# A change to a kernel

A Trainium2 kernel in Tile for eight cores. Each change is traced through the code before it is run; then its result is given, and at the end why.

## The inputs

From the reference program:

~~~python
kernel_name = 'mk_xattn_seq_d2_seqx_r2_84c247'
~~~

The reference program's inputs, by name, type and shape, before any split over the cores:

~~~text
x: bfloat16 [8, 224, 512]
ctx_1024: bfloat16 [8, 750, 512]
L0_xattn_W_qkv: bfloat16 [1536, 512]
L0_xattn_b_qkv: bfloat16 [1536]
L0_xattn_W_o: bfloat16 [512, 512]
L0_xattn_b_o: bfloat16 [512]
L0_xattn_ln_gamma: bfloat16 [512]
L0_xattn_ln_beta: bfloat16 [512]
L1_xattn_Wq: bfloat16 [512, 512]
L1_xattn_bq: bfloat16 [512]
L1_xattn_Wk: bfloat16 [512, 512]
L1_xattn_bk: bfloat16 [512]
L1_xattn_Wv: bfloat16 [512, 512]
L1_xattn_bv: bfloat16 [512]
L1_xattn_Wo: bfloat16 [512, 512]
L1_xattn_bo: bfloat16 [512]
L1_xattn_gamma: bfloat16 [512]
L1_xattn_beta: bfloat16 [512]
~~~

## The kernel

This version passes the check below.

~~~python
import concourse.tile as tile
import concourse.bass as bass
from concourse import mybir
from concourse.libnrt import PhysicalAddress
from concourse.masks import make_identity
from concourse.replica_groups import get_dma_mask_from_physical, logical_to_physical_core_id
def input_shard_spec():
    a = ("core_a", "core_b", "hbm")
    return {"x": (a, None, None), "ctx_1024": (a, None, None)}
KVN = [128, 128, 128, 128, 128, 110]
HALVES = [(0, 128), (128, 96)]
GROUPS = [(0, 1, 4, 5), (2, 3, 6, 7), (8, 9, 12, 13), (10, 11, 14, 15)]
SCALE = 1.0 / (32.0 ** 0.5)
def kernel(tc, ins, outs):
    nc = tc.nc
    bf = mybir.dt.bfloat16
    f32 = mybir.dt.float32
    AF = mybir.ActivationFunctionType
    ALU = mybir.AluOpType
    out = outs[0]
    import contextlib
    with contextlib.ExitStack() as es:
        sb = es.enter_context(tc.tile_pool(name="sbp", bufs=1))
        wk = es.enter_context(tc.tile_pool(name="wkp", bufs=2))
        ps_s = es.enter_context(tc.tile_pool(name="ps_s", bufs=2, space=bass.MemoryType.PSUM))
        ps_a = es.enter_context(tc.tile_pool(name="ps_a", bufs=1, space=bass.MemoryType.PSUM))
        ps_c = es.enter_context(tc.tile_pool(name="ps_c", bufs=1, space=bass.MemoryType.PSUM))
        ps_m = es.enter_context(tc.tile_pool(name="ps_m", bufs=2, space=bass.MemoryType.PSUM))
        ident = sb.tile([128, 128], bf, name="ident")
        make_identity(nc, ident[:])
        mhalf = sb.tile([128, 1], f32, name="mhalf")
        nc.gpsimd.memset(mhalf[:], -0.5)
        ctx_n = sb.tile([128, 6, 512], bf, name="ctx_n")
        x_n = sb.tile([128, 2, 512], bf, name="x_n")
        cx = ins["ctx_1024"]
        qkv = ins["L0_xattn_W_qkv"]
        c5 = cx[0, 0:640, :].rearrange("(k p) d -> p k d", p=128)
        wkn = sb.tile([128, 2, 512], bf, name="wkn")
        wqn = sb.tile([128, 2, 512], bf, name="wqn")
        wk_src = qkv[512:1024, :].rearrange("(t p) i -> p t i", p=128)
        wq_src = qkv[0:512, :].rearrange("(t p) i -> p t i", p=128)
        nc.sync.dma_start(out=wkn[:, 0, :], in_=wk_src[:, 0, :])
        nc.sync.dma_start(out=ctx_n[:, 0:2, :], in_=c5[:, 0:2, :])
        nc.sync.dma_start(out=ctx_n[:, 2:4, :], in_=c5[:, 2:4, :])
        nc.sync.dma_start(out=wqn[:, 0, :], in_=wq_src[:, 0, :])
        nc.sync.dma_start(out=x_n[:, 0, :], in_=ins["x"][0, 0:128, :])
        nc.sync.dma_start(out=ctx_n[:, 4, :], in_=c5[:, 4, :])
        nc.sync.dma_start(out=ctx_n[:110, 5, :], in_=cx[0, 640:750, :])
        nc.sync.dma_start(out=wkn[:, 1, :], in_=wk_src[:, 1, :])
        nc.sync.dma_start(out=x_n[:96, 1, :], in_=ins["x"][0, 128:224, :])
        nc.sync.dma_start(out=wqn[:, 1, :], in_=wq_src[:, 1, :])
        biasA_n = sb.tile([12, 128], bf, name="biasA_n")
        biasB_n = sb.tile([20, 128], bf, name="biasB_n")
        def row(ap):
            return ap.rearrange("(t p) -> t p", p=128)
        nc.gpsimd.dma_start(out=biasA_n[:], in_=row(ins["L0_xattn_b_qkv"][:]))
        for i, nm in enumerate(["L1_xattn_bq", "L1_xattn_bk", "L0_xattn_ln_gamma", "L0_xattn_ln_beta", "L1_xattn_bv"]):
            nc.gpsimd.dma_start(out=biasB_n[4 * i:4 * i + 4, :], in_=row(ins[nm][:]))
        BQ = [0, 12]
        BK = [4, 16]
        G0, B0 = 20, 24
        BV = [8, 28]
        WT = {}
        def loadw(nm, ap):
            t = sb.tile([128, 4, 512], bf, name="wt_" + nm)
            nc.sync.dma_start_transpose(out=t[:], in_=ap)
            WT[nm] = t
        WT["k0"] = sb.tile([128, 4, 512], bf, name="wt_k0")
        WT["q0"] = sb.tile([128, 4, 512], bf, name="wt_q0")
        def bcast(nm, ap, eng=None):
            t = sb.tile([128, 512], bf, name=nm)
            (eng or nc.sync).dma_start(out=t[:], in_=ap.partition_broadcast(128))
            return t
        loadw("v0", qkv[1024:1536, :])
        nc.sync.dma_start_transpose(out=WT["k0"][:, :, 256:512], in_=qkv[768:1024, :])
        nc.sync.dma_start_transpose(out=WT["q0"][:, :, 256:512], in_=qkv[256:512, :])
        loadw("k1", ins["L1_xattn_Wk"][:, :])
        loadw("o0", ins["L0_xattn_W_o"][:, :])
        bob = [bcast("bob0", ins["L0_xattn_b_o"][:])]
        loadw("q1", ins["L1_xattn_Wq"][:, :])
        loadw("v1", ins["L1_xattn_Wv"][:, :])
        bob.append(bcast("bob1", ins["L1_xattn_bo"][:]))
        gb0 = bcast("gb0", ins["L0_xattn_ln_gamma"][:])
        bb0 = bcast("bb0", ins["L0_xattn_ln_beta"][:])
        loadw("o1", ins["L1_xattn_Wo"][:, :])
        gb1 = bcast("gb1", ins["L1_xattn_gamma"][:])
        bb1 = bcast("bb1", ins["L1_xattn_beta"][:])
        P = []
        for i in range(24):
            t = sb.tile([128, 2, 4, 128], bf, name=f"P{i}")
            if i >= 12:
                nc.gpsimd.memset(t[:, :, :, 96:128], 0.0)
            P.append(t)
        pcount = [0]
        ctxT = sb.tile([128, 4, 768], bf, name="ctxT")
        xT = sb.tile([128, 4, 224], bf, name="xT")
        x1T = sb.tile([128, 4, 224], bf, name="x1T")
        biasT = sb.tile([128, 32], f32, name="biasT")
        KT = [sb.tile([128, 4, 768], bf, name=f"KT{l}") for l in range(2)]
        QT = [sb.tile([128, 4, 224], bf, name=f"QT{l}") for l in range(2)]
        V = [sb.tile([128, 6, 16, 33], bf, name=f"V{l}") for l in range(2)]
        for l in range(2):
            nc.gpsimd.memset(KT[l][:, :, 750:768], 0.0)
            nc.gpsimd.memset(V[l][:, :, :, 32:33], 1.0)
        def T(dst_ps, src, n):
            nc.tensor.transpose(dst_ps, src, ident[:n, :n])
        TAGS = {"m": ps_m, "s": ps_s, "c": ps_c, "av": ps_a}
        def pro_ps(tag):
            return TAGS[tag].tile([128, 4, 128], bf, name="ptr", tag=tag)
        def evac(dst, src, eng):
            if eng == 0:
                nc.vector.tensor_copy(dst, src)
            else:
                nc.scalar.copy(dst, src)
        def tr_ctx(k, eng, tag):
            n = KVN[k]
            pt = pro_ps(tag)
            for j in range(4):
                T(pt[:, j, :n], ctx_n[:n, k, j * 128:(j + 1) * 128], n)
            evac(ctxT[:, :, k * 128:k * 128 + n], pt[:, :, :n], eng)
        def tr_x(hf, eng, tag):
            q0, qn = HALVES[hf]
            pt = pro_ps(tag)
            for j in range(4):
                T(pt[:, j, :qn], x_n[:qn, hf, j * 128:(j + 1) * 128], qn)
            evac(xT[:, :, q0:q0 + qn], pt[:, :, :qn], eng)
        def tr_w(nm, src, t, eng, tag):
            pt = pro_ps(tag)
            for j in range(4):
                T(pt[:, j, :], src[:, t, j * 128:(j + 1) * 128], 128)
            evac(WT[nm][:, :, t * 128:(t + 1) * 128], pt[:], eng)
        def tr_bias(src, n, off, tag="c"):
            pt = TAGS[tag].tile([128, 20], bf, name="ptb", tag=tag)
            T(pt[:, :n], src[:, :], n)
            nc.vector.tensor_copy(biasT[:, off:off + n], pt[:, :n])
        KC = [(0, 512), (512, 238)]
        KC = [(0, 512), (512, 238), (0, 256), (256, 256)]
        def kproj(l, t, c, act=False):
            c0, cn = KC[c]
            pk = ps_m.tile([128, 512], f32, name="pk", tag="m")
            for j in range(4):
                nc.tensor.matmul(pk[:, :cn], WT[f"k{l}"][:, j, t * 128:(t + 1) * 128],
                                 ctxT[:, j, c0:c0 + cn], start=(j == 0), stop=(j == 3))
            bias = biasT[:, BK[l] + t:BK[l] + t + 1]
            if act:
                nc.scalar.activation(KT[l][:, t, c0:c0 + cn], pk[:, :cn], AF.Identity, bias=bias)
            else:
                nc.vector.tensor_scalar(KT[l][:, t, c0:c0 + cn], pk[:, :cn], bias, None, op0=ALU.add)
        def vproj(l, k, act=False):
            n = KVN[k]
            pv = ps_m.tile([128, 16, 32], f32, name="pv", tag="m")
            for j in range(4):
                nc.tensor.matmul(pv[:n], ctxT[:, j, k * 128:k * 128 + n], WT[f"v{l}"][:, j, :],
                                 start=(j == 0), stop=(j == 3))
            if act:
                nc.scalar.copy(V[l][:n, k, :, 0:32], pv[:n])
            else:
                nc.vector.tensor_copy(V[l][:n, k, :, 0:32], pv[:n])
        def qproj0(t, q0=0, q1=224, tag="c"):
            pq = TAGS[tag].tile([128, 224], f32, name="pq", tag=tag)
            for j in range(4):
                nc.tensor.matmul(pq[:, :q1 - q0], WT["q0"][:, j, t * 128:(t + 1) * 128], xT[:, j, q0:q1],
                                 start=(j == 0), stop=(j == 3))
            nc.vector.tensor_scalar(QT[0][:, t, q0:q1], pq[:, :q1 - q0], biasT[:, BQ[0] + t:BQ[0] + t + 1], None, op0=ALU.add)
        def qproj1(hf):
            q0, qn = HALVES[hf]
            pq = ps_c.tile([128, 4, 128], f32, name="pq1", tag="c")
            for t in range(4):
                for j in range(4):
                    nc.tensor.matmul(pq[:, t, :qn], WT["q1"][:, j, t * 128:(t + 1) * 128],
                                     x1T[:, j, q0:q0 + qn], start=(j == 0), stop=(j == 3))
            nc.vector.tensor_tensor(QT[1][:, :, q0:q0 + qn], pq[:, :, :qn],
                                    biasT[:, BQ[1]:BQ[1] + 4].unsqueeze(2).to_broadcast([128, 4, qn]), op=ALU.add)
        dens = sb.tile([128, 2, 2, 2, 8], f32, name="dens")
        res = {}
        pows = {}
        xr = {}
        ctxT_o = {(l, hf): sb.tile([128, 4, 128], bf, name=f"co{l}{hf}") for l in range(2) for hf in range(2)}
        STEPS = [(l, hf, sg, kind) for l in range(2) for hf in range(2) for sg in range(2) for kind in (0, 2, 1)]
        loc = {}
        def scores(i, parts):
            l, hf, sg, kind = STEPS[i]
            q0, qn = HALVES[hf]
            ss = {p: ps_s.tile([128, 2, 4, 128], f32, name=f"s{p}", tag="s") for p in parts}
            pp = {p: P[(2 * i + p) % len(P)] for p in parts}
            if kind < 2:
                seq = [(2 * sg + kind, k, k) for k in range(4)]
            else:
                seq = [(2 * sg + r, 4 + e, 2 * r + e) for r in range(2) for e in range(2)]
            for t, k, slot in seq:
                for g in range(4):
                    p = g // 2
                    if p not in parts:
                        continue
                    nc.tensor.matmul(ss[p][:, g % 2, slot, :qn], KT[l][32 * g:32 * g + 32, t, k * 128:(k + 1) * 128],
                                     QT[l][32 * g:32 * g + 32, t, q0:q0 + qn], start=True, stop=True,
                                     tile_position=(32 * g, 0))
                    loc[l, hf, 4 * t + g, k] = (pp[p], g % 2, slot)
            for p in parts:
                nc.scalar.activation(pp[p][:, :, :, :qn], ss[p][:, :, :, :qn], AF.Exp, scale=SCALE)
        avt = {}
        KORD = [[0, 1, 2, 3, 4, 5], [4, 5, 0, 1, 2, 3]]
        def av_part(l, hf, t, first, last, tag="av"):
            if first:
                avt[l, hf] = TAGS[tag].tile([128, 8, 33], f32, name="av", tag=tag)
            av = avt[l, hf]
            for h in range(4 * t, 4 * t + 4):
                for i, k in enumerate(KORD[t % 2]):
                    p, b, slot = loc[l, hf, h, k]
                    n = KVN[k]
                    nc.tensor.matmul(av[:, h % 8, :], p[:n, b, slot, :], V[l][:n, k, h, :], start=(i == 0), stop=(i == 5))
            if last:
                q0, qn = HALVES[hf]
                a = 0 if t % 2 == 0 or not first else 4
                z = 4 * (t % 2) + 4
                d = dens[:qn, l, hf, t // 2, a:z]
                nc.vector.reciprocal(d, av[:qn, a:z, 32])
                cn = wk.tile([128, 8, 32], bf, name="cn", tag="cn")
                nc.vector.tensor_tensor(cn[:qn, a:z], av[:qn, a:z, 0:32], d.unsqueeze(2).to_broadcast([qn, z - a, 32]), op=ALU.mult)
                cnt[l, hf, t] = (cn, [(2 * (t // 2) + x, x) for x in range(a // 4, z // 4)])
        cnt = {}
        def tc_part(l, hf, t):
            q0, qn = HALVES[hf]
            cn, js = cnt[l, hf, t]
            pool, tag = (ps_m, "m") if l == 1 and hf == 1 else (ps_c, "c")
            pt = pool.tile([128, 2, 128], bf, name="ptc", tag=tag)
            cf = cn[:].rearrange("p h d -> p (h d)")
            for i, (j, x) in enumerate(js):
                T(pt[:, i, :qn], cf[:qn, x * 128:(x + 1) * 128], qn)
            j0, jn = js[0][0], len(js)
            nc.vector.tensor_tensor(ctxT_o[l, hf][:, j0:j0 + jn, :qn], pt[:, :jn, :qn],
                                    biasT[:, BV[l] + j0:BV[l] + j0 + jn].unsqueeze(2).to_broadcast([128, jn, qn]), op=ALU.add)
        pot = {}
        def po_part(l, hf, js):
            q0, qn = HALVES[hf]
            if (l, hf) not in pot:
                pot[l, hf] = ps_c.tile([128, 512], f32, name="po", tag="c")
                if (l, hf) == (1, 1):
                    for i, part in enumerate(xr[1, 1]):
                        nc.tensor.matmul(pot[l, hf][:qn], ident[:qn, :qn], part[:qn], start=(i == 0), stop=False)
            po = pot[l, hf]
            for j in js:
                nc.tensor.matmul(po[:qn], ctxT_o[l, hf][:, j, :qn], WT[f"o{l}"][:, j, :],
                                 start=(j == 0 and (l, hf) != (1, 1)), stop=(j == 3))
            if not js:
                return
            if js[-1] == 3:
                ln_part(l, hf)
        lnx = {}
        def ln_part(l, hf):
            q0, qn = HALVES[hf]
            po = pot[l, hf]
            if (l, hf) == (1, 1):
                y = po
            else:
                y = wk.tile([128, 512], f32, name="y", tag="y")
                nc.vector.tensor_tensor(y[:qn], po[:qn], xr[l, hf][:qn], op=ALU.add)
            st = wk.tile([128, 6], f32, name="st", tag="st")
            nc.vector.bn_stats(st[:qn], y[:qn])
            mv = wk.tile([128, 2], f32, name="mv", tag="mv")
            nc.vector.bn_aggr(mv[:qn], st[:qn])
            ve = wk.tile([128, 1], f32, name="ve", tag="ve")
            nc.vector.tensor_scalar_add(ve[:qn], mv[:qn, 1:2], 1e-5)
            rs = wk.tile([128, 1], f32, name="rs", tag="rs")
            pows[l, hf] = nc.gpsimd.tensor_tensor(rs[:qn], ve[:qn], mhalf[:qn], op=ALU.pow)
            if l == 0:
                xh = wk.tile([128, 512], bf, name="xh", tag="xh")
                nc.vector.tensor_scalar(xh[:qn], y[:qn], mv[:qn, 0:1], rs[:qn], op0=ALU.subtract, op1=ALU.mult)
                lnx[hf] = xh
            else:
                yo = sb.tile([128, 512], bf, name=f"yo{hf}")
                tt = wk.tile([128, 512], f32, name="tt", tag="tt")
                for c in (slice(0, 256), slice(256, 512)):
                    nc.vector.scalar_tensor_tensor(tt[:qn, c], y[:qn, c], mv[:qn, 0:1], gb1[:qn, c], op0=ALU.subtract, op1=ALU.mult)
                for c in (slice(0, 256), slice(256, 512)):
                    nc.vector.scalar_tensor_tensor(yo[:qn, c], tt[:qn, c], rs[:qn], bb1[:qn, c], op0=ALU.mult, op1=ALU.add)
                res[hf] = yo
        def tx_part(hf):
            q0, qn = HALVES[hf]
            xh = lnx[hf]
            pt = ps_m.tile([128, 4, 128], bf, name="ptx", tag="m")
            for j in range(4):
                T(pt[:, j, :qn], xh[:qn, j * 128:(j + 1) * 128], qn)
            for j in range(4):
                nc.vector.tensor_scalar(x1T[:, j, q0:q0 + qn], pt[:, j, :qn], biasT[:, G0 + j:G0 + j + 1],
                                        biasT[:, B0 + j:B0 + j + 1], op0=ALU.mult, op1=ALU.add)
            t = sb.tile([128, 512], f32, name=f"xr1_{hf}")
            nc.gpsimd.tensor_tensor(t[:qn], xh[:qn], gb0[:qn], op=ALU.mult)
            nc.gpsimd.tensor_tensor(t[:qn], t[:qn], bb0b[:qn], op=ALU.add)
            xr[1, hf] = t
            if hf == 1:
                hi = sb.tile([128, 512], bf, name="xhi")
                lo = sb.tile([128, 512], bf, name="xlo")
                nc.gpsimd.tensor_copy(hi[:qn], t[:qn])
                nc.gpsimd.tensor_tensor(lo[:qn], t[:qn], hi[:qn], op=ALU.subtract)
                xr[1, hf] = (hi, lo)
        warm = sb.tile([128, 128], bf, name="warm")
        nc.vector.memset(warm[:], 0.5)
        wps = ps_a.tile([128, 128], f32, name="wps", tag="av")
        for hf, (q0, qn) in enumerate(HALVES):
            t = sb.tile([128, 512], f32, name=f"xr0_{hf}")
            nc.gpsimd.tensor_tensor(t[:qn], x_n[:qn, hf, :], bob[0][:qn], op=ALU.add)
            xr[0, hf] = t
        bb0b = sb.tile([128, 512], f32, name="bb0b")
        nc.gpsimd.tensor_tensor(bb0b[:], bb0[:], bob[1][:], op=ALU.add)
        S = lambda i: scores(i, (0, 1))
        S0 = lambda i: scores(i, (0,))
        S1 = lambda i: scores(i, (1,))
        AV = lambda l, hf, t: av_part(l, hf, t, t % 2 == 0, t % 2 == 1)
        K, VV, Q, TC, PO, TX, Q1 = kproj, vproj, qproj0, tc_part, po_part, tx_part, qproj1
        ALL = [0, 1, 2, 3]
        with tc.manual_schedule(engines={mybir.EngineType.PE}):
            def W(n, tag="m"):
                for _ in range(n):
                    wt = TAGS[tag].tile([128, 512], f32, name="wt", tag=tag)
                    nc.tensor.matmul(wt[:], ident[:], ctxT[:, 0, 0:512], start=True, stop=True)
            for _ in range(18):
                nc.tensor.matmul(wps[:], warm[:], warm[:], start=True, stop=True)
            tr_w("k0", wkn, 0, 0, "m")
            tr_ctx(0, 1, "s")
            tr_ctx(1, 0, "s")
            tr_bias(biasA_n, 12, 0, "m")
            tr_ctx(2, 1, "c")
            tr_ctx(3, 0, "av")
            K(0, 0, 2)
            tr_w("q0", wqn, 0, 1, "m")
            tr_x(0, 0, "s")
            K(0, 0, 3, True)
            Q(0, 0, 128, "c")
            tr_ctx(4, 1, "av")
            tr_ctx(5, 0, "s")
            S(0)
            tr_w("k0", wkn, 1, 0, "av")
            K(0, 0, 1); tr_x(1, 0, "c"); K(0, 1, 1); tr_w("q0", wqn, 1, 0, "av"); Q(0, 128, 224, "m"); VV(0, 0, True); Q(1); K(0, 1, 0)
            S(1)
            tr_bias(biasB_n, 20, 12); VV(0, 1, True)
            S(2)
            K(0, 2, 0); Q(2); VV(0, 2, True)
            S(3)
            K(0, 2, 1); K(0, 3, 1); Q(3); VV(0, 3, True)
            S(4)
            K(0, 3, 0); VV(0, 4, True)
            S(5)
            VV(0, 5, True); K(1, 0, 0)
            S(6)
            AV(0, 0, 0); AV(0, 0, 1); K(1, 0, 1)
            S(7)
            AV(0, 0, 2); TC(0, 0, 1); AV(0, 0, 3); K(1, 1, 0); TC(0, 0, 3)
            S(8)
            K(1, 1, 1); PO(0, 0, ALL)
            S(9)
            AV(0, 1, 0); K(1, 2, 0, True); AV(0, 1, 1); K(1, 2, 1)
            S(10)
            TX(0); TC(0, 1, 1); K(1, 3, 0, True); Q1(0)
            S(11)
            AV(0, 1, 2); VV(1, 0, True)
            S(12)
            AV(0, 1, 3); VV(1, 1); TC(0, 1, 3); K(1, 3, 1)
            S(13)
            PO(0, 1, ALL); W(1)
            S(14)
            VV(1, 2); W(1)
            S(15)
            VV(1, 3); TX(1); W(1)
            S(16)
            VV(1, 4); Q1(1)
            S(17)
            VV(1, 5); AV(1, 0, 0)
            S0(18); AV(1, 0, 1); S1(18); W(1)
            S0(19); AV(1, 0, 2); S1(19); TC(1, 0, 1); W(1)
            S0(20); AV(1, 0, 3); S1(20); W(1)
            S0(21); TC(1, 0, 3); W(1); S1(21); PO(1, 0, ALL)
            S0(22); AV(1, 1, 0); S1(22); W(2)
            S0(23); AV(1, 1, 1); S1(23); av_part(1, 1, 2, True, True, "m"); PO(1, 1, []); TC(1, 1, 1)
            W(1, "s"); PO(1, 1, [0, 1])
            TC(1, 1, 2)
            av_part(1, 1, 3, True, True)
            PO(1, 1, [2])
            W(2, "s")
            TC(1, 1, 3)
            W(2, "s")
            PO(1, 1, [3])
        ev = [sb.tile([128, 7, 512], bf, name=f"ev{hf}") for hf in range(2)]
        EV = [ev[0][:], ev[1][:96]]
        with tc.collective(replica_groups=[list(range(8))], shared_outs=EV, sems=2) as cc:
            for sig in cc.barrier_signals:
                tc.add_manual_dep(sig, pows[1, 0].ins.name, mybir.DependencyInfo(mybir.DependencyClass.NoSync, mybir.DependencyReason.DATA), reason="late")
            for hf, (q0, qn) in enumerate(HALVES):
                recv = cc.sems[hf]
                for arm in tc.SwitchCoreId([mybir.EngineType.Pool, mybir.EngineType.SP], n=128):
                    rank = arm.logical % 8
                    base = arm.logical - rank
                    root = logical_to_physical_core_id(base, arm.node_id_4)
                    if rank:
                        pa = PhysicalAddress.from_phys(root, node_id=arm.node_id_4)
                        mask = get_dma_mask_from_physical(arm.pa.phys, root)
                        cc.remote_dma(ev[hf][:qn, rank - 1, :], res[hf][:qn], remote_sem=recv,
                                      pid=pa.pnc, routing_id=pa.rid, dma_engine_mask=mask)
                    else:
                        inc = sum(bin(get_dma_mask_from_physical(
                            logical_to_physical_core_id(base + r, arm.node_id_4), root)).count("1") for r in range(1, 8))
                        if hf == 0:
                            cc.wait_entry_barrier(synchronizes=EV)
                        cc.wait_inc(recv, inc, acquire=[EV[hf]])
                        nc.sync.dma_start(out=out[0, q0:q0 + qn, :], in_=res[hf][:qn])
                        nc.sync.dma_start(out=out[1:8, q0:q0 + qn, :].rearrange("b p f -> p b f"), in_=ev[hf][:qn])
~~~

## The check

Each version is built for the chip and then run in the instruction-level simulator with its race detector on. The run must end, and the outputs must be finite and agree with the reference within bounds. A version can fail by a data race, a semaphore race, a deadlock, NaN or inf, wrong values, a read of memory that it has not written, or a refusal by the build. The simulator fills memory that was never written with NaN and refuses most reads of bytes that still belong to an earlier tile. Tile gives a tile its slot at its first write; tiles of one tag take their slots in the order in which the code first writes them, while other ready work may be reordered; a deadlock over slots is found when the kernel is built. The race detector takes semaphore waits and drains, with what follows from them, as order. Queue order serves between TensorE's matmuls and transposes, except in the row-tile case below; on another engine it does not order a compute instruction's write after an earlier compute instruction's read, whatever the distance. It also counts as data races, when nothing orders them, two engines on one PSUM bank and 32-partition quadrant, reads included; two matmuls from different row tiles of one tiling mode into one bank and quadrant; and two Pool instructions in which different Q7 cores both read or both write the same 16 partitions, the cores being counted from each operand's start partition. A wait on an engine's compute instruction covers its earlier compute instructions. Most reads of SBUF or PSUM bytes last written under another tensor's name are refused, padding included.

## Change 1, to the kernel above

~~~diff
--- before.py
+++ after.py
@@ -314,6 +314,9 @@
                 for _ in range(n):
                     wt = TAGS[tag].tile([128, 512], f32, name="wt", tag=tag)
                     nc.tensor.matmul(wt[:], ident[:], ctxT[:, 0, 0:512], start=True, stop=True)
+            def H():
+                wt = ps_m.tile([128, 512], f32, name="wt", tag="m")
+                nc.tensor.matmul(wt[:, :256], ident[:], ctxT[:, 0, 0:256], start=True, stop=True)
             for _ in range(18):
                 nc.tensor.matmul(wps[:], warm[:], warm[:], start=True, stop=True)
             tr_w("k0", wkn, 0, 0, "m")
@@ -353,32 +356,29 @@
             S(10)
             TX(0); TC(0, 1, 1); K(1, 3, 0, True); Q1(0)
             S(11)
-            AV(0, 1, 2); VV(1, 0, True)
+            AV(0, 1, 2)
             S(12)
-            AV(0, 1, 3); VV(1, 1); TC(0, 1, 3); K(1, 3, 1)
+            VV(1, 0); AV(0, 1, 3)
             S(13)
-            PO(0, 1, ALL); W(1)
+            K(1, 3, 1); TC(0, 1, 3); VV(1, 1)
             S(14)
-            VV(1, 2); W(1)
+            PO(0, 1, ALL); VV(1, 2)
             S(15)
-            VV(1, 3); TX(1); W(1)
+            VV(1, 3)
             S(16)
-            VV(1, 4); Q1(1)
+            VV(1, 4); TX(1)
             S(17)
-            VV(1, 5); AV(1, 0, 0)
-            S0(18); AV(1, 0, 1); S1(18); W(1)
-            S0(19); AV(1, 0, 2); S1(19); TC(1, 0, 1); W(1)
-            S0(20); AV(1, 0, 3); S1(20); W(1)
-            S0(21); TC(1, 0, 3); W(1); S1(21); PO(1, 0, ALL)
-            S0(22); AV(1, 1, 0); S1(22); W(2)
+            VV(1, 5); Q1(1); AV(1, 0, 0)
+            S0(18); AV(1, 0, 1); S1(18); H()
+            S0(19); AV(1, 0, 2); S1(19); TC(1, 0, 1); H()
+            S0(20); AV(1, 0, 3); S1(20); H()
+            S0(21); H(); TC(1, 0, 3); S1(21); H()
+            S0(22); PO(1, 0, ALL); S1(22)
+            AV(1, 1, 0)
             S0(23); AV(1, 1, 1); S1(23); av_part(1, 1, 2, True, True, "m"); PO(1, 1, []); TC(1, 1, 1)
-            W(1, "s"); PO(1, 1, [0, 1])
-            TC(1, 1, 2)
             av_part(1, 1, 3, True, True)
-            PO(1, 1, [2])
-            W(2, "s")
-            TC(1, 1, 3)
-            W(2, "s")
+            PO(1, 1, [0, 1]); TC(1, 1, 2); W(1, "s"); TC(1, 1, 3); PO(1, 1, [2])
+            W(1, "s")
             PO(1, 1, [3])
         ev = [sb.tile([128, 7, 512], bf, name=f"ev{hf}") for hf in range(2)]
         EV = [ev[0][:], ev[1][:96]]
~~~

### Trace

1. The hunks, in order.
 - A helper `H()` is added. It takes a `[128, 512]` f32 tile of tag "m" in `ps_m`, and one matmul writes `wt[:, :256]` from `ident` and `ctxT[:, 0, 0:256]`.
 - After S(11): `VV(1, 0, True)` moves behind S(12) and loses `True`. VV(1,1), TC(0,1,3) and K(1,3,1) move behind S(13).
 - PO(0,1) moves behind S(14), TX(1) behind S(16), and Q1(1) behind S(17). Three W(1) go.
 - Steps 18 to 22: W becomes H at 18 to 21 (two H at 21) and W(2) goes at 22, PO(1,0,ALL) sits between S0(22) and S1(22), and AV(1,1,0) follows S1(22).
 - Tail: av_part(1,1,3) comes before PO(1,1,[0,1]). TC(1,1,2) and TC(1,1,3) move ahead of PO [2], with W(1,"s") twice.

2. Step indices. `STEPS` runs l, hf, sg, then kind in (0, 2, 1). Index 12 is (1,0,0,0): t=0, k 0 to 3. Index 13 is kind 2: t=0 and 1, k 4 and 5. Index 14 is t=1. Indices 15, 16, 17 repeat this for t=2 and 3. Indices 18 to 23 are the same for hf=1.

3. Is KT[1] ready? S(16) is the first reader of t=3 with k 4 and 5, which K(1,3,1) writes. It now runs after S(13), three steps earlier. S(17) reads t=3, k 0 to 3, from K(1,3,0) after S(10). The t=2 pieces come after S(9). All are written before they are read.

4. Is QT[1] ready? S(12) reads columns 0:128, from Q1(0) after S(10). S0(18) is the first reader of columns 128:224, and `VV(1, 5); Q1(1); AV(1, 0, 0)` stands directly before it. Q1(1) reads x1T columns 128:224 from TX(1), placed after S(16). TX(1) takes `lnx[1]`, set when PO(0,1,ALL) reaches `js[-1] == 3`, after S(14). PO(0,1) reads `ctxT_o[0, 1]`: j 0 and 1 from TC(0,1,1) after S(10), j 2 and 3 from TC(0,1,3) after S(13). `cnt[0,1,3]` comes from AV(0,1,3) after S(12). The Python dictionaries are also filled before each lookup.

5. V[1] and the AV operands. VV(1,k) for k=0 to 5 follow S(12) to S(17) in turn, and AV(1,0,0), the first reader, comes after VV(1,5). Without `True`, VV(1,0) uses `nc.vector.tensor_copy` from PSUM to bf16 SBUF, which VectorE may do. AV(1,1,0) needs steps 18 and 19, AV(1,1,1) needs 19 and 20, av_part(1,1,2) needs 21 and 22, and av_part(1,1,3) needs 22 and 23. Each is placed after them.

6. Are P buffers overwritten too early? Buffer `P[(2 * i + p) % len(P)]` repeats after 12 steps. S(12) rewrites step 0's pair, read by AV(0,0,0). S(18) rewrites step 6's, read by AV(0,1,0) after S(9). S(23) rewrites step 11's, read by AV(0,1,3), now after S(12). Columns 96:128 of P12 to P23 stay zero because hf=1 writes only `:qn`, 96 columns. No reader is left behind its overwriter.

7. Tag "c", one slot. The new order is TC(0,1,1), Q1(0), TC(0,1,3), PO(0,1), Q1(1), TC(1,0,1), TC(1,0,3), PO(1,0), PO(1,1). Each tile before the last is read by VectorE soon after its matmuls: pq1 by the bias add, ptc by the bias add, po by the y add. None of those reads needs a later PE item. po(1,1) is taken by `PO(1, 1, [])` and held to the end; later transposes for l=1, hf=1 go to `ps_m` by `pool, tag = (ps_m, "m")`. So nothing waits on "c" behind it.

8. Tag "av", one slot. AV(0,1,2) takes it and AV(0,1,3) finishes it, with S(12) and VV(1,0) between, neither of which uses "av". AV(1,0,0/1), AV(1,0,2/3) and AV(1,1,0/1) follow in pairs. av_part(1,1,3) takes it alone after AV(1,1,1), whose last reader is the cn multiply. With `first` true and t=3, a=4 and z=8, so only positions 4 to 7 of the tile (`h % 8`) are written and only those are read.

9. Tag "m", two slots, at the tail: H five times, av(1,1,2), ptc for TC(1,1,1), ptc for TC(1,1,2), ptc for TC(1,1,3). H has no reader, so its slot is free after its matmul, and the next owner is also written by TensorE. ptc(1,1,2) replaces av(1,1,2), which its cn multiply has read. ptc(1,1,3) replaces ptc(1,1,1), read by the bias add. Nothing circular.

10. Could the cn ring of two deadlock? `cn = wk.tile(..., tag="cn")` gives cn(1,1,1), cn(1,1,2), cn(1,1,3). The third needs cn(1,1,1) released by the transposes of TC(1,1,1). Those stand on PE before av_part(1,1,3), whose matmuls the third cn needs. TC(1,1,1) itself needs an "m" slot; the final H has already vacated it. The later TC(1,1,2) still reads cn(1,1,2), undisturbed. The order printed leaves no cycle on cn.

11. po accumulation for (1,1). `start=(i == 0)` opens with xhi, and xlo adds. j=0 and 1, then 2, then 3 accumulate; `stop=(j == 3)` is last. As the Trainium skill's PSUM page states, a first matmul clears written-bits across its bank and quadrants. TC(1,1,2), W and TC(1,1,3) interleave, but they write "m" and "s" banks, so po's bits survive. xhi and xlo are written by TX(1), after S(16).

12. PSUM hazards from row tiles. Scores put g%2 in separate banks and p in separate slots. W(1,"s") reuses score slots after Exp has read them, so a wait through ScalarE separates them. H contracts over all 128 rows and uses only "m" banks, whose matmuls and transposes all have operands starting at partition 0. H's operand columns 0:256 of ctxT were written by tr_ctx(0) and tr_ctx(1); `wt[:, 256:]` is never read. Bank count is unchanged: 4 + 1 + 1 + 2 = 8.

13. Pool and collective. `pows[1, 0]` is still set by PO(1,0,ALL), before `tc.add_manual_dep`. The barrier, semaphore increments and output DMAs are untouched. TX(1)'s Pool work all starts at partition 0, so the cores' shares coincide.

14. Weighing: no read precedes its writer, no ring closes a cycle, and removed W matmuls produced nothing that was read. The riskiest new access is av_part(1,1,3) moving ahead of TC(1,1,2), closed by TC(1,1,1) preceding it on PE and releasing the first cn slot. The forecast is a pass.

Verdict before the run: it passes the check (chance of passing: 92 in 100).

### Result

The version passed the check.

## Why change 1 passed

A near version read memory that it had not written, or went out of bounds:

~~~text
concourse.bass_interp.WorkerFailure: Worker process crashed during simulation: 1 (exit code 1), 2 (exit code 1), 3 (exit code 1), 4 (exit code 1), 5 (exit code 1), 6 (exit code 1), 7 (exit code 1), 8 (exit code 1)
Worker 1 raised RuntimeError: Attempt to read data for sbuf tensor V1_214 (id: 61) accessed memory that's partially uninitialized
(The other workers' errors are in this exception's `raised`, and on stderr.)
~~~

From that version to this one:

~~~diff
--- before.py
+++ after.py
@@ -369,5 +369,5 @@
             VV(1, 4); TX(1)
             S(17)
-            AV(1, 0, 0); VV(1, 5); Q1(1)
+            VV(1, 5); Q1(1); AV(1, 0, 0)
             S0(18); AV(1, 0, 1); S1(18); H()
             S0(19); AV(1, 0, 2); S1(19); TC(1, 0, 1); H()
~~~

The easiest place to break was the V[1] chain. `VV(1, k)` is now spread one per step from `S(12)` to `S(17)`, so its last piece lands right beside the first consumer. `av_part` for l=1 runs `for i, k in enumerate(KORD[t % 2])`, all six k for every head, with `V[l][:n, k, h, :]` as the moving operand. So `AV(1, 0, 0)` already needs k=5, which only `VV(1, 5)` writes, apart from the ones column that `nc.gpsimd.memset(V[l][:, :, :, 32:33], 1.0)` fills.

The line that keeps it right is `VV(1, 5); Q1(1); AV(1, 0, 0)`. The near version had `AV(1, 0, 0); VV(1, 5); Q1(1)`, and its run stopped with a read of `V1_214` that was "partially uninitialized". That fits the code: for k=5 column 32 was written and columns 0:32 were not. The matmul is likely the k=5 one of `AV(1, 0, 0)`; the message names the tensor, not the instruction.

The rule comes from the code and the message: a read traced before its writer has no earlier write to wait for, and for a matmul operand like this one the simulator refuses the unwritten bytes.

The other moved writers also precede their readers: `K(1, 3, 1)` before `S(16)`, `TX(1)` before `Q1(1)`, and `Q1(1)` before `S0(18)`.

On a chip. No chip run of this version is shown, and a pass in the simulator leaves that open.

The trace in hindsight. The forecast was right. Step 5 decided it: it places `VV(1, 5)` before `AV(1, 0, 0)`, the pair that the near version reversed. Steps 3 and 4 close the K and Q moves.

Step 1 is false in saying that `TC(1, 1, 2)` moves ahead of `PO(1, 1, [2])`: it already stood there before the change, and only `TC(1, 1, 3)` moves ahead of it.

Step 14 names `av_part(1, 1, 3)` ahead of `TC(1, 1, 2)` as the riskiest access; the near version's run shows the V[1] order as a place that breaks. The cn ordering of step 10 holds: `TC(1, 1, 1)` precedes `av_part(1, 1, 3)`. The pass settles the slot doubts of steps 7 to 10 for the build and the simulator.

To carry over. When producers of a buffer's slices are spread out one per step towards their consumer, check which slices the first consumer reads; here the first attention matmul group reads all six context blocks, so the last `VV` must be traced before it.
